# A change to a kernel

A Trainium2 kernel in raw Bass. Each change is traced through the code before it is run; then its result is given, and at the end why.

## The inputs

The reference program's inputs, by name, type and shape:

~~~text
x: float32 [12500, 128]
src: int32 [200000]
dst: int32 [200000]
edge_weight1: float32 [200000, 1]
L0_gnn_W1: float32 [256, 256]
L0_gnn_b1: float32 [256]
L0_gnn_W2: float32 [512, 128]
L0_gnn_b2: float32 [128]
L1_gnn_W_in: float32 [128, 128]
L1_gnn_b_in: float32 [128]
L1_gnn_Wq: float32 [2, 128, 128]
L1_gnn_bq: float32 [2, 128]
L1_gnn_Wk: float32 [2, 128, 128]
L1_gnn_bk: float32 [2, 128]
L1_gnn_Wv: float32 [2, 128, 128]
L1_gnn_bv: float32 [2, 128]
L1_gnn_We: float32 [2, 1, 128]
L1_gnn_Wskip: float32 [2, 128, 128]
L1_gnn_bskip: float32 [2, 128]
L1_gnn_Wbeta: float32 [2, 384, 1]
L1_gnn_bn_gamma: float32 [2, 128]
L1_gnn_bn_beta: float32 [2, 128]
~~~

## The kernel

This version passes the check below. Parts that the changes do not touch are left out, as marked.

~~~python
from contextlib import ExitStack, contextmanager
import concourse.bass as bass
from concourse import mybir
ALU = mybir.AluOpType
ACT = mybir.ActivationFunctionType
AX_X = mybir.AxisListType.X
F32 = mybir.dt.float32
I32 = mybir.dt.int32
P = 128
N = 12500
E = 200000
D = 128
HID = 256
HEADS = 4
C = D // HEADS
LAYERS = 2
EPS = 1e-5
BIG = 1e30
NB = -(-N // P)
NP = NB * P
CH = 32
GR = 4
KG = CH // GR
STEPS = -(-(-(-E // P) + NB - 1) // (P)) * P
STEPS = STEPS if STEPS % (2 * CH) == 0 else STEPS + CH
NC_ = STEPS // CH
PAIRS = NC_ // 2
SJ = STEPS // P
HALVES = ((0, SJ // 2), (SJ // 2, SJ))
RW = 3 * P + 2
GB = 7
NG = NB // GB
GN = GB * P
QW = D + HEADS
AW = HEADS * (C + 2)
MW = D + 1
RING = 2 * CH
# ... lines 38 to 45 left out
EARLY = 8
SUM_BANKS = 4
# ... lines 48 to 50 left out
class Chain:
    def __init__(self, eng, sem):
        self.eng, self.sem, self.base, self.n = eng, sem, 0, 0
    def link(self, ins):
        self.n += 1
        ins.then_inc(self.sem, 1)
        self.eng.wait_ge(self.sem, self.base + self.n)
    def mark(self, ins):
        self.n += 1
        ins.then_inc(self.sem, 1)
        return self.n
    def need(self, mark):
        self.eng.wait_ge(self.sem, self.base + mark)
# ... lines 64 to 72 left out
def room(nc, phase):
    with ExitStack() as ctx:
        def sb(name, shape, dt=F32):
            return ctx.enter_context(nc.sbuf_tensor(f"{phase}_{name}", shape, dt))
        def psum(name, shape):
            return ctx.enter_context(nc.psum_tensor(f"{phase}_{name}", shape, F32))
        sems = []
        def sem(name):
            sems.append(nc.alloc_semaphore(f"{phase}_{name}"))
            return sems[-1]
# ... lines 83 to 87 left out
def bc(ap, dim, shape):
    return ap.unsqueeze(dim).to_broadcast(shape)
def declare(nc, t, ctx):
    def dram(name, shape, dt=F32):
        return nc.dram_tensor(name, shape, dt, kind="Internal").ap()
    def sb(name, shape, dt=F32):
        return ctx.enter_context(nc.sbuf_tensor(name, shape, dt))
# ... lines 95 to 99 left out
    t.end_d = dram("last_step_group_of_block", [NB], I32)
# ... lines 101 to 105 left out
    t.h_d = dram("sage_in", [NP, D])
    t.p_d = dram("sage_hidden_projected", [NP, D])
    t.r_d = dram("sage_own_part", [NP, D])
    t.u_d = dram("sage_own_hidden", [2, P, NP])
    t.g_d = dram("sage_hidden_transposed", [2, P, NP])
    t.z_d = dram("logits_and_x", [NP, D])
# ... lines 112 to 117 stand in the diff
    t.ident = sb("identity", [P, P])
    t.minus = sb("minus_partition", [P, 1])
# ... lines 120 to 122 left out
def declare_sums(nc, t, ctx):
    t.acc = ctx.enter_context(nc.sbuf_tensor("sums", [P, NB * AW], F32))
def setup_phase(nc, t, x, edge_rows, last_dst):
    with room(nc, "setup") as (sb, psum, sem):
# ... lines 127 to 133 left out
        part = sb("part", [P, 1])
# ... lines 135 to 153 left out
        need = sb("need", [SJ, P], I32)
# ... lines 155 to 173 left out
        ps = psum("ps_turn", [P, 4, 512])
# ... lines 175 to 184 left out
        with nc.Block() as block:
            @block.sync
            def _(sp):
                with nc.allow_non_contiguous_dma("small tables"):
                    sp.dma_start(lastd[:, :], last_dst.partition_broadcast(P)).then_inc(last_in, 16)
# ... lines 190 to 212 left out
            def _(pool):
                pool.iota(t.iota[:, :], [[1, P]], 0, 0, allow_small_or_imprecise_dtypes=True).then_inc(iotas, 1)
                pool.iota(part[:, :], [[0, 1]], 0, 1, allow_small_or_imprecise_dtypes=True).then_inc(iotas, 1)
# ... lines 216 to 218 left out
                pool.iota(first[:, :], [[P, SJ]], 1 - NB, 0, allow_small_or_imprecise_dtypes=True).then_inc(iotas, 1)
# ... lines 220 to 344 left out
            def _(act):
                def copies(n):
                    for j in range(*HALVES[n]):
# ... lines 348 to 350 left out
                        act.activation(srec_i[:, P * j:P * j + P], ps[:, j % 4, RK * P:4 * P], ACT.Copy).then_inc(copied, 1)
# ... lines 352 to 376 left out
    last = NG // 2 - 1
# ... lines 378 to 459 left out
class OwnHidden:
# ... lines 461 to 465 left out
        self.hT = sb("own_hT", [P, SPAN])
# ... lines 467 to 469 left out
        self.w_in, self.turned, self.copied, self.made, self.taken = (
            sem(f"own_{k}") for k in ("w_in", "turned", "copied", "made", "taken"))
# ... lines 472 to 497 left out
    def scalar(self, act, turn):
# ... lines 499 to 510 left out
        if not (isinstance(n, int) and n == 0):
# ... lines 512 to 515 left out
            for c in range(2):
                act.activation(self.out[:, b, c, :], self.psH[:, c, :], ACT.Identity,
                               bias=self.b1s[:, c:c + 1]).then_inc(self.taken, 1)
# ... lines 519 to 524 left out
class OwnOutput:
# ... lines 526 to 532 left out
        self.ps = psum("ps_own_out", [P, 512])
        self.w_in, self.ones_ready, self.made, self.taken = (sem(f"own_{k}") for k in ("w_in", "ones_ready", "made", "taken"))
# ... lines 535 to 540 left out
    def tensor(self, pe, turn):
# ... lines 542 to 545 left out
        if not (isinstance(n, int) and n >= SPANS):
# ... lines 547 to 549 left out
            for j in range(2):
                at = self.ps[:, D * j:D * j + D]
# ... lines 552 to 575 left out
def sage_edges(nc, t, table, src_cols, tag, own, weight, bias):
    with room(nc, tag) as (sb, psum, sem):
        own = own(t, weight, bias, sb, psum, sem)
# ... lines 579 to 584 left out
        need = sb("need", [1, STEPS // EARLY], I32)
# ... lines 586 to 588 left out
        ps = psum("ps_sums", [P, SUM_BANKS * 512])
# ... lines 590 to 595 left out
        with nc.Block() as block:
# ... lines 597 to 658 left out
            def _(act):
                def release(c, k):
# ... lines 661 to 666 left out
                    act.wait_ge(sel_built, KG * c + k + 1)
                    act.sem_inc(sel_ready, 1)
                def build(c, h, k, used):
                    if used is not None:
                        act.wait_ge(sums_ready, KG * used + k + 1)
                    lo = h * CH + k * GR
                    for i in range(GR):
                        act.activation(sel[:, lo + i, :], t.iota[:, :], ACT.Abs,
                                       bias=rel[:, bass.ds(c * CH + (k * GR + i), 1)], scale=-1.0).then_inc(away_ready, 1)
# ... lines 676 to 702 left out
            def _(dve):
                chain = Chain(dve, chain_v)
                def flush(block, b):
# ... lines 706 to 708 left out
                    dve.memset(ps[:, b * 512:b * 512 + MW], 0.0).then_inc(bank_free, 1)
                own.vector(dve)
                dve.memset(msg[:, :].rearrange("p (s w) -> p s w", w=MW)[:, :, D:MW], 1.0).then_inc(ones_set, 1)
                for b in range(SUM_BANKS):
                    dve.memset(ps[:, b * 512:b * 512 + MW], 0.0).then_inc(bank_free, 1)
# ... lines 714 to 721 left out
            def _(pe):
                places = [pe.alloc_register(f"{tag}_slot{i}") for i in range(CH // 2)]
                banks = [pe.alloc_register(f"{tag}_bank{i}") for i in range(CH // 2)]
# ... lines 725 to 729 left out
                def chunk_sums(g, h):
                    c2 = g * 4 + 2 * h
                    for k in range(KG):
                        q = k // (KG // 2)
                        if k % (KG // 2) == 0:
                            at = loaded(places, slot, (c2 + q) * (CH // 2), RING - 1)
                            to = loaded(banks, bank, (c2 + q) * (CH // 2), SUM_BANKS - 1)
                        pe.wait_ge(sel_ready, g * (2 * KG) + (h * KG + k + 1))
# ... lines 738 to 754 left out
def sage_dense(nc, t, w1, w2):
    with room(nc, "sage_dense") as (sb, psum, sem):
# ... lines 757 to 766 left out
        psP = psum("ps_proj", [P, 1024])
        w_in, mean_ready, turned, copied, hid_made, both_ready, hid_ready, out_made, nbr_ready, inv_ready, chain_v = (
            sem(k) for k in ("w_in", "mean_ready", "turned", "copied", "hid_made", "both_ready", "hid_ready", "out_made",
# ... lines 770 to 773 left out
        with nc.Block() as block:
            @block.sync
            def _(sp):
# ... lines 777 to 780 left out
                sp.dma_start(w1s[:, :], w1[P:2 * P, :]).then_inc(w_in, 16)
                sp.dma_start(w2s[:, :, :], w2[HID:2 * HID, :].rearrange("(c k) o -> k c o", k=P)).then_inc(w_in, 16)
# ... lines 783 to 798 left out
            def _(dve):
                chain = Chain(dve, chain_v)
                def average(n):
# ... lines 802 to 808 left out
                    dve.tensor_tensor(mean[:, n % 2, :, :], a[:, :, 0:D], bc(iv, 2, [P, GB, D]), ALU.mult).then_inc(mean_ready, 1)
                def add_own(n):
                    dve.wait_ge(hid_made, n + 1)
                    dve.wait_ge(own_in[n % 2], 16 * (n // 2) + 16)
                    for c in range(2):
                        if n >= 1:
                            dve.wait_ge(hid_ready, 2 * n - 1 + c)
                        dve.tensor_tensor(both[:, c, :], psH[:, c, 0:GN], own[:, n % 2, c, :], ALU.add).then_inc(both_ready, 1)
# ... lines 817 to 823 left out
            def _(pe):
# ... lines 825 to 848 left out
                pe.wait_ge(w_in, 32)
# ... lines 850 to 858 left out
            def _(act):
                def copy(n):
# ... lines 861 to 863 left out
                    act.activation(aT[:, n % 2, :], psT[:, 0:GN], ACT.Copy).then_inc(copied, 1)
                def rectify(n):
# ... lines 866 to 868 left out
                    for c in range(2):
                        act.wait_ge(both_ready, 2 * n + c + 1)
                        act.activation(hid[:, n % 2, c, :], both[:, c, :], ACT.Relu).then_inc(hid_ready, 1)
                def take(n):
# ... lines 873 to 875 left out
                    act.activation(nbr[:, n % 2, :, :], psP[:, 0:GN].rearrange("p (j d) -> p j d", d=D), ACT.Copy).then_inc(nbr_ready, 1)
                copy(0)
                for n in range(NG + 1):
                    if n + 1 < NG:
                        copy(n + 1)
                    if n < NG:
                        rectify(n)
# ... lines 883 to 900 stand in the diff
    with room(nc, "output") as (sb, psum, sem):
        ws = sb("ws", [P, KVW])
        bs = sb("bs", [P, KVW])
        web = sb("web", [P, D])
        tmp = sb("tmp", [P, D])
        win = sb("win", [P, D])
        bin_ = sb("bin", [P, 1])
        y = sb("y", [P, 3, GB, D])
        e = sb("e", [P, GB, D])
        top = sb("top", [P, NB])
        down = sb("down", [P, NB])
        tot = sb("tot", [P, NB])
        lse = sb("lse", [P, NB])
        stats = sb("stats", [P, GB, 6])
        mv = sb("mv", [P, 2, GB, 2])
        var = sb("var", [P, NB])
        rstd = sb("rstd", [P, NB])
        away = sb("away", [P, NB])
        half = sb("half", [P, 2, GB])
# ... lines 920 to 926 stand in the diff
        psP = psum("ps_proj", [P, 4, 512])
        w_in, w_ready, mean_ready, y_ready, down_ready, exp_done, tot_ready, lse_ready, z_ready, var_ready = (
            sem(k) for k in ("w_in", "w_ready", "mean_ready", "y_ready", "down_ready", "exp_done", "tot_ready", "lse_ready",
                             "z_ready", "var_ready"))
        ln_ready, hn_ready, turned, copied, win_done, res_ready, proj_ready, qkv_ready, z_out, chain_v, chain_p = (
# ... lines 932 to 942 stand in the diff
            @block.sync
            def _(sp):
                def load(n):
                    if n >= 3:
                        sp.wait_ge(z_ready, n - 2)
                        sp.wait_ge(exp_done, n - 2)
# ... lines 949 to 955 stand in the diff
                load(2)
                for i in range(NG + 2):
# ... lines 958 to 960 left out
                    if i + 3 < NG:
                        load(i + 3)
# ... lines 963 to 976 stand in the diff
            def _(pool):
                chain = Chain(pool, chain_p)
                link = chain.link
                def mean(n):
                    pool.tensor_tensor(z_of(n), z_of(n), bc(per_block(t.inv, n), 2, [P, GB, D]), ALU.mult).then_inc(mean_ready, 1)
# ... lines 982 to 1004 left out
            def _(dve):
                chain = Chain(dve, chain_v)
                link = chain.link
                def logits(n):
                    dve.wait_ge(mean_ready, n + 1)
                    dve.wait_ge(r_in[n % 3], 16 * (n // 3) + 16)
# ... lines 1011 to 1014 left out
                def moments(n):
# ... lines 1016 to 1025 left out
                    link(dve.tensor_copy(bits[:, :], per_block(var, n).bitcast(I32)))
                    dve.tensor_scalar(per_block(rstd, n).bitcast(I32), bits[:, :], -0.5, ROOT_BITS,
# ... lines 1028 to 1045 stand in the diff
                    if i == 2:
                        dve.wait_ge(w_ready, 1)
                    if i < NG:
                        moments(i)
                    if i >= 2:
                        if i < NG:
                            dve.wait_ge(z_ready, i + 1)
                        for part in range(len(QUADS)):
                            take(i - 2, part)
# ... lines 1055 to 1057 left out
            def _(pe):
# ... lines 1059 to 1065 left out
                def into(n):
                    pe.wait_ge(copied, n + 1)
                    if n >= 1:
                        pe.wait_ge(res_ready, n)
                    for lo, hi in SPLIT:
                        last = pe.matmul(psW[:, lo:hi], win[:, :], hT[:, n % 2, lo:hi], start=True, stop=True)
                    last.then_inc(win_done, 1)
                def project(n, part):
# ... lines 1074 to 1084 stand in the diff
                for i in range(NG + 2):
                    if 0 <= i - 1 < NG:
# ... lines 1087 to 1096 left out
            def _(act):
                def exponentials(n, lo, hi):
# ... lines 1099 to 1101 left out
                    for j in range(lo, hi):
                        at = n * GB + j
                        last = act.activation(e[:, j, :], y[:, n % 3, j, :], ACT.Exp, bias=down[:, at:at + 1],
                                              accum_out=tot[:, at:at + 1])
                    if hi == GB:
                        last.then_inc(exp_done, 1)
                def apply(n):
# ... lines 1109 to 1111 left out
                    for j in range(GB):
                        at = n * GB + j
                        last = act.activation(hn[:, n % 2, j, :], z_of(n)[:, j, :], ACT.Relu, bias=away[:, at:at + 1],
                                              scale=rstd[:, at:at + 1])
                    last.then_inc(hn_ready, 1)
                def copy(n):
                    act.wait_ge(turned, n + 1)
                    if n >= 2:
                        act.wait_ge(win_done, n - 1)
# ... lines 1121 to 1130 stand in the diff
                    if 0 <= i - 1 < NG:
                        apply(i - 1)
# ... lines 1133 to 1142 left out
def chunk(g, half):
    return g * 2 + half, half, g
# ... lines 1145 to 1150 stand in the diff
ADDS = (0, 7, 14, 20, 26, CH)
PAIRS_OF = ((0, 4), (4, 7), (7, 10), (10, 13), (13, KP))
def conv_edges(nc, t, tag):
    with room(nc, tag) as (sb, psum, sem):
        HR = HEADS * CH
        kv = sb("kv", [P, RING, 2 * D])
# ... lines 1157 to 1185 left out
        psC = psum("ps_sums", [P, BANKS, 512])
        psM = psum("ps_small", [P, 512])
        rows = psM[0:HR, 0:P]
        psEnds = psM[0:HEADS, P:P + 2 * CH]
        psSides = psM[0:HR, 192:192 + 2 * CH]
        psFac = psM[:, 256:256 + HEADS]
        psExp = psM[:, 264:264 + HR]
# ... lines 1193 to 1198 stand in the diff
        sel_ready, selT_ready, awayT_ready, place_used, q_ready, q_used = (
            sem(k) for k in ("sel_ready", "selT_ready", "awayT_ready", "place_used", "q_ready", "q_used"))
# ... lines 1201 to 1205 left out
        def sums_of(h, step):
            w = (step % PAIR) * AW
# ... lines 1208 to 1213 stand in the diff
            @block.sync
            def _(sp):
                flat = t.place_d.rearrange("c n -> (c n)")
                steps = t.b_d.rearrange("c n -> (c n)")
                def places(c, h, g, q):
                    sp.wait_ge(place_used, 4 * c + q + 1)
                    sp.dma_start(place[:, q % 2, :], flat[bass.ds(c * (CH * P) + q * (2 * GR * P), 2 * GR * P)]
                                 .partition_broadcast(P)).then_inc(place_in[q % 2], 16)
                for g in range(PAIRS):
                    for h in range(2):
# ... lines 1224 to 1234 left out
                        sp.dma_start(stp[:, h, :, :], t.step_d[bass.ds(c * CH, CH), :].partition_broadcast(HEADS)).then_inc(wd_in[h], 16)
# ... lines 1236 to 1240 left out
            def _(pool):
                with pool.Fori(0, PAIRS) as g:
                    for h in range(2):
                        c = g * 2 + h
                        pool.wait_ge(src_in[h], 16 * g + 16)
                        for k in range(KG):
                            pool.wait_ge(sums_ready, KP * c + 2 * k + 2)
                            pool.sem_inc(go_p, 1)
                            for i in range(GR):
                                j = k * GR + i
                                pool.indirect_dma_start(
                                    kv[:, h * CH + j, :], None, t.kv_d,
                                    bass.IndirectOffsetOnAxis(ap=src[:, h, j:j + 1], axis=0)).then_inc(gathered[h * KG + k], 16)
            @block.vector
            def _(dve):
                chain = Chain(dve, chain_v)
                link, mark, need = chain.link, chain.mark, chain.need
                regs = [dve.alloc_register(f"{tag}_sumblock{i}") for i in range(CH // 2)]
                for s, n in ((scored, 2), (wd_used, 2), (blk_used, 2), (q_used, 2), (ps_used, 2)):
# ... lines 1260 to 1266 stand in the diff
                    dve.wait_ge(q_ready, KG * c + k + 1 + SELG)
                    dve.wait_ge(gathered[h * KG + k], 16 * GR * g + 16 * GR)
                    return mark(dve.tensor_tensor(keys, query(k)[:, :, :, 0:D], keys, ALU.mult))
                def score_sum(a, k):
                    c, h, g = a
                    return mark(dve.tensor_reduce(score[:, h, :, k * GR:k * GR + GR].rearrange("p h i -> p i h"),
                                                  slots(h, k)[:, :, 0:D].rearrange("p i (h c) -> p i h c", h=HEADS),
                                                  AX_X, ALU.add))
                def edge_term(a, k):
# ... lines 1276 to 1279 left out
                    dve.tensor_tensor(qwe[:, :, k * GR:k * GR + GR].rearrange("p h (b s) -> p b s h", s=2),
                                      query(k)[:, :, :, D:QW], bc(w, 3, [P, 2, 2, HEADS]), ALU.mult).then_inc(q_used, 1)
                def scores(a, k):
                    m = multiply(a, k)
                    edge_term(a, k)
                    need(m)
# ... lines 1286 to 1306 left out
                def softmax(b, fill):
# ... lines 1308 to 1310 left out
                    dve.wait_ge(q_used, KG * c + KG + 2)
# ... lines 1312 to 1314 left out
                    dve.tensor_tensor(near, near, bc(wd[:, h, 1, :], 1, [P, HEADS, CH]), ALU.add).then_inc(scored, 1)
# ... lines 1316 to 1341 left out
                    at = blocks_of(b, 0)
# ... lines 1343 to 1354 left out
                    dve.tensor_tensor(below[:, :], rows, top[:, :], ALU.subtract).then_inc(below_ready, 1)
# ... lines 1356 to 1369 left out
                def stages(a, b):
                    c, h, g = b
                    before = [None]
                    def add(step, at):
# ... lines 1374 to 1380 left out
                        acc = t.acc[:, bass.ds(at[step % (CH // 2)] * AW, AW)]
                        ins = dve.tensor_tensor(acc, acc, sums_of(h, step), ALU.add)
                        if step % PAIR < PAIR - 1:
                            before[0] = mark(ins)
# ... lines 1385 to 1389 left out
                    at = softmax(b, fill)
                    weigh(b, 0)
                    before[0] = rescaled(b, at)
                    for k in range(1, KG):
                        weigh(b, k)
                    for k in range(NEAR, KG):
# ... lines 1396 to 1399 left out
                        for step in range(lo, hi):
                            if step == CH // 2:
                                at = blocks_of(b, 1)
                            add(step, at)
# ... lines 1404 to 1411 stand in the diff
                    stages(chunk(g + 1, 1), chunk(g + 1, 0))
                stages(None, chunk(PAIRS - 1, 1))
            @block.tensor
            def _(pe):
# ... lines 1416 to 1418 left out
                def loaded():
                    return [pe.snap(r, min_val=0, max_val=NB - 1) for r in regs]
# ... lines 1421 to 1427 left out
                def queries(a, k, at):
                    c, h, g = a
                    pe.wait_ge(selT_ready, KG * c + k + 1)
                    pe.wait_ge(q_used, KG * c + k + 1)
                    for i in range(GR):
                        last = pe.matmul(psQ[:, 2 * (k % 2) + i // 2, (i % 2) * QW:(i % 2) * QW + QW],
# ... lines 1434 to 1436 left out
                def sums(b, lo, hi):
                    c, h, g = b
                    for j in range(lo, hi):
                        k = j // (GR // PAIR)
                        if j % (GR // PAIR) == 0:
                            pe.wait_ge(pv_ready, KG * c + k + 1)
                            pe.wait_ge(sel_ready, KG * c + k + 1)
# ... lines 1444 to 1448 left out
                def stages(a, b, following):
                    c, h, g = b
                    at = loaded()
                    pe.wait_ge(scored, c + 1 + 2)
                    pe.sem_inc(go_t, 1)
                    pe.transpose(rows, score[:, h, :, :].rearrange("p h t -> p (h t)"), t.ident[:, :]).then_inc(rows_ready, 1)
                    if a is not None:
                        queries(a, 1, at)
# ... lines 1457 to 1464 left out
                    if a is not None:
                        queries(a, 2, at)
# ... lines 1467 to 1472 left out
                    for k in range(NEAR, KG):
                        if a is not None:
                            if k == KG // 2:
                                at = blocks_of(a, 1)
                            queries(a, k, at)
# ... lines 1478 to 1488 stand in the diff
                    stages(chunk(g + 1, 0), chunk(g, 1), chunk(g + 1, 1))
                    stages(chunk(g + 1, 1), chunk(g + 1, 0), chunk(g + 2, 0))
# ... lines 1491 to 1494 left out
            def _(act):
                act.sem_inc(place_used, 2)
                act.sem_inc(rel_used, 2)
                def select(b, k):
# ... lines 1499 to 1502 left out
                    for i in range(GR):
                        j = k * GR + i
                        act.activation(sel[:, k % SELG, i, :], t.iota[:, :], ACT.Abs, bias=rel[:, h, j:j + 1],
                                       scale=-1.0).then_inc(away_ready, 1)
                    act.wait_ge(away_ready, CH * c + GR * k + GR)
                    act.activation(sel[:, k % SELG, :, :], sel[:, k % SELG, :, :], ACT.Relu, bias=1.0,
# ... lines 1509 to 1511 left out
                def select_turned(a, k):
# ... lines 1513 to 1516 left out
                    act.wait_ge(q_ready, KG * c + k + 1)
                    act.activation(selT[:, k % SELG, :], place[:, q % 2, (k % 2) * GR * P:(k % 2 + 1) * GR * P], ACT.Abs,
                                   bias=t.minus[:, 0:1]).then_inc(awayT_ready, 1)
                    act.wait_ge(awayT_ready, KG * c + k + 1)
# ... lines 1521 to 1556 left out
def conv_after(nc, t, layer, a, out):
    final = layer == LAYERS - 1
    with room(nc, f"after{layer}") as (sb, psum, sem):
        web = sb("web", [P, D])
# ... lines 1561 to 1565 left out
        gamma, beta, var, std, mul, shift = (sb(k, [P, 1]) for k in ("gamma", "beta", "var", "std", "mul", "shift"))
        stats = sb("stats", [P, 2 * NG, 6])
# ... lines 1568 to 1574 stand in the diff
        wide = sb("wide", [P, GB, HEADS, C])
        xrT = sb("xrT", [P, 3, GN])
        outT = sb("outT", [P, 3, GN])
        gate = sb("gate", [P, GN])
        if not final:
            ws = sb("ws", [P, KVW])
            bs = sb("bs", [P, KVW])
            pweb = sb("pweb", [P, D])
            tmp = sb("tmp", [P, D])
        ps = psum("ps", [P, 4 * 1024])
        psX, psO, psL = ps[:, 0:GN], ps[:, 1024:1024 + GN], ps[:, 2048:2048 + GN]
        psP = ps[:, 0:2048].rearrange("p (b w) -> p b w", w=512)
        full4 = [P, GB, HEADS, C]
        w_in, p_in, w_ready, p_ready, front_ready, out_ready, skip_ready, xr_ready, turned, copied = (
            sem(k) for k in ("w_in", "p_in", "w_ready", "p_ready", "front_ready", "out_ready", "skip_ready", "xr_ready",
# ... lines 1590 to 1593 left out
        rel_ready, new_ready, proj_ready, qkv_ready, back_turned, lifted, res_ready, h_out, chain_v, chain_p = (
            sem(k) for k in ("rel_ready", "new_ready", "proj_ready", "qkv_ready", "back_turned", "lifted", "res_ready",
                             "h_out", "chain_v", "chain_p"))
        h_in = [sem(f"h_in{n}") for n in range(NG)]
        x_in = [sem(f"x_in{n}") for n in range(NG if final else 0)]
        stored = [sem(f"stored{b}") for b in range(3 if final else 2)]
# ... lines 1600 to 1603 left out
        def x_of(n):
            return t.acc[:, n * GB * AW:n * GB * AW + GN]
        def skip_of(n):
            return t.qreg[:, n * GN:(n + 1) * GN].rearrange("p (j d) -> p j d", d=D)
# ... lines 1608 to 1611 left out
        with nc.Block() as block:
            @block.sync
            def _(sp):
                def load(n):
                    sp.dma_start(hT[:, columns(n)], t.hT_d[:, columns(n)]).then_inc(h_in[n], 16)
                sp.dma_start(web[:, :], a["L1_gnn_We"][layer].rearrange("a d -> (a d)").partition_broadcast(P)).then_inc(w_in, 16)
                sp.dma_start(wskip[:, :], a["L1_gnn_Wskip"][layer]).then_inc(w_in, 16)
                sp.dma_start(wbeta[:, :], a["L1_gnn_Wbeta"][layer].rearrange("(k d) a -> d (k a)", k=3),
                             allow_slow_non_contiguous=True).then_inc(w_in, 16)
                sp.dma_start(bskip[:, :], a["L1_gnn_bskip"][layer].rearrange("(d a) -> d a", a=1),
                             allow_slow_non_contiguous=True).then_inc(w_in, 16)
                load(0)
                load(1)
# ... lines 1625 to 1631 stand in the diff
                    for n in range(NG):
                        sp.dma_start(skip_of(n), rows_of(t.z_d, n)).then_inc(x_in[n], 16)
                    for n in range(NG):
                        sp.wait_ge(res_ready, n + 1)
                        sp.dma_start(rows_of(out, n), outT[:, n % 3, :].rearrange("p (j d) -> p j d", d=D)).then_inc(stored[n % 3], 16)
                else:
                    for i in range(NG + 1):
                        if i < NG:
                            sp.wait_ge(new_ready, i + 1)
                            sp.dma_start(t.hT_d[:, columns(i)], hT[:, columns(i)]).then_inc(h_out, 16)
                        if i >= 1:
                            n = i - 1
                            sp.wait_ge(qkv_ready, 4 * n + 4)
                            sp.dma_start(rows_of(t.kv_d, n), kv[:, n % 2, :, :]).then_inc(stored[n % 2], 16)
# ... lines 1646 to 1649 left out
            def _(dve):
                chain = Chain(dve, chain_v)
                link = chain.link
                def front(n):
# ... lines 1654 to 1660 left out
                    dve.tensor_tensor(made[:, n % 2, :, :, :], g[:, :, 2 * HEADS:AW].rearrange("p j (h c) -> p j h c", h=HEADS),
                                      bc(r, 3, full4), ALU.mult).then_inc(front_ready, 1)
# ... lines 1663 to 1667 left out
                def moments(n):
                    dve.wait_ge(x_ready, n + 1)
                    part = min(GN, N - n * GN) // 2
                    for k in range(2):
                        last = dve.bn_stats(stats[:, 2 * n + k, :], x_of(n)[:, k * part:(k + 1) * part])
# ... lines 1673 to 1675 left out
                dve.wait_ge(w_in, 96)
                link(dve.tensor_tensor(wcols[:, 0:1], wbeta[:, 0:1], wbeta[:, 2:3], ALU.add))
                link(dve.tensor_tensor(wcols[:, 1:2], wbeta[:, 1:2], wbeta[:, 2:3], ALU.subtract))
# ... lines 1679 to 1685 stand in the diff
                    if each(0, NG, i - 1):
                        gated(i - 1)
# ... lines 1688 to 1697 left out
                def new(n):
                    dve.wait_ge(rel_ready, n + 1)
# ... lines 1700 to 1713 stand in the diff
                    dve.wait_ge(lifted, n + 1)
                    if n >= 3:
                        dve.wait_ge(stored[n % 3], 16 * (n // 3))
                    dve.tensor_tensor(outT[:, n % 3, :], skip_of(n).rearrange("p j d -> p (j d)"),
                                      ps[:, 1024 * (n % 2):1024 * (n % 2) + GN], ALU.add).then_inc(res_ready, 1)
                new(0)
                for i in range(NG):
                    if i + 1 < NG:
                        new(i + 1)
                    if final:
                        result(i)
                    else:
                        if i == 0:
                            dve.wait_ge(p_ready, 1)
                        for part in range(len(QUADS)):
                            take(i, part)
            @block.gpsimd
            def _(pool):
# ... lines 1732 to 1743 left out
                pool.wait_ge(w_in, 96)
# ... lines 1745 to 1757 left out
            def _(pe):
                def skip(n):
# ... lines 1760 to 1762 left out
                    for lo, hi in SPLIT:
                        last = pe.matmul(psX[:, lo:hi], wskip[:, :], hT[:, n * GN + lo:n * GN + hi], start=True, stop=True)
                    last.then_inc(skip_ready, 1)
                def turn(n):
# ... lines 1767 to 1769 left out
                    for j in range(GB):
                        last = pe.transpose(psO[:, P * j:P * j + P], made[:, n % 2, j, :, :].rearrange("p h c -> p (h c)"),
# ... lines 1772 to 1781 left out
                    last.then_inc(logit_ready, 1)
                def project(n, part):
# ... lines 1784 to 1794 stand in the diff
                    if n >= 2:
                        pe.wait_ge(res_ready, n - 1)
                    for j in range(GB):
                        at = 1024 * (n % 2) + P * j
                        last = pe.transpose(ps[:, at:at + P], hT[:, n * GN + P * j:n * GN + P * j + P], t.ident[:, :])
                    last.then_inc(back_turned, 1)
                pe.wait_ge(w_in, 96)
                pe.wait_ge(w_ready, 1)
# ... lines 1803 to 1809 left out
                if not final:
                    pe.wait_ge(p_ready, 1)
                for n in range(NG):
                    if final:
# ... lines 1814 to 1818 left out
            def _(act):
                def enter(n):
# ... lines 1821 to 1823 left out
                    act.activation(xrT[:, n % 3, :], psX, ACT.Identity, bias=bskip[:, 0:1]).then_inc(xr_ready, 1)
# ... lines 1825 to 1837 left out
                act.wait_ge(w_in, 96)
                act.wait_ge(w_ready, 1)
# ... lines 1840 to 1854 left out
def lay_out(inputs):
# ... lines 1856 to 1865 left out
    rows = dst.reshape(STEPS, P)
# ... lines 1867 to 1876 left out
    a.update(x=x, edge_rows=rec, last_dst=np.ascontiguousarray(rows[:, P - 1]),
             src_cols=np.ascontiguousarray(src.reshape(STEPS, P).T))
# ... lines 1879 to 1889 left out
        for layer in range(LAYERS):
# ... lines 1891 to 1904 left out
~~~

## The check

Each version is built for the chip and then run in the instruction-level simulator with its race detector on. The run must end, and the outputs must be finite and agree with the reference within bounds. A version can fail by a data race, a semaphore race, a deadlock, NaN or inf, wrong values, a read of memory that it has not written, or a refusal by the build. The simulator fills memory that was never written with NaN and refuses most reads of bytes that still belong to an earlier tile.

## Change 1, to the kernel above

~~~diff
--- before.py
+++ after.py
@@ -112,6 +112,9 @@
     t.hT_d = dram("conv_in_transposed", [P, NP])
     t.kv_d = dram("key_value", [NP, 2 * D])
     t.qreg = sb("query_table", [P, NB * QW])
+    t.hT = t.qreg[:, NB * (QW - D):]
+    t.wq = sb("query_weights", [P, QW])
+    t.bq = sb("query_bias", [P, QW])
     t.inv = sb("inverse_degree", [P, NB])
     t.lift = sb("softmax_shift", [P, NB])
     t.iota = sb("iota_row", [P, P])
@@ -883,18 +886,18 @@
                     if n >= 1:
                         take(n - 1)
 SCALE = float(C) ** -0.5
-KVW = QW + 2 * D
+KVW = 2 * D
 QUADS = ((0, 2), (2, 4), (4, 6), (6, GB))
-def project_weights(sp, w_in, ws, bs, web, a, layer):
-    for lo, name in ((0, "q"), (QW, "k"), (QW + D, "v")):
-        sp.dma_start(ws[:, lo:lo + D], a[f"L1_gnn_W{name}"][layer]).then_inc(w_in, 16)
-        sp.dma_start(bs[:, lo:lo + D], a[f"L1_gnn_b{name}"][layer].partition_broadcast(P)).then_inc(w_in, 16)
+def project_weights(sp, t, w_in, ws, bs, web, a, layer):
+    for w, b, lo, name in ((t.wq, t.bq, 0, "q"), (ws, bs, 0, "k"), (ws, bs, D, "v")):
+        sp.dma_start(w[:, lo:lo + D], a[f"L1_gnn_W{name}"][layer]).then_inc(w_in, 16)
+        sp.dma_start(b[:, lo:lo + D], a[f"L1_gnn_b{name}"][layer].partition_broadcast(P)).then_inc(w_in, 16)
     sp.dma_start(web[:, :], a["L1_gnn_We"][layer].rearrange("a d -> (a d)").partition_broadcast(P)).then_inc(w_in, 16)
-def edge_query_weights(dve, link, ws, bs, web, tmp):
-    for w in (ws, bs):
+def edge_query_weights(dve, t, link, web, tmp):
+    for w in (t.wq, t.bq):
         link(dve.tensor_tensor(tmp[:, :], w[:, 0:D], web[:, :], ALU.mult))
         link(dve.tensor_reduce(w[:, D:QW], tmp[:, :].rearrange("p (h c) -> p h c", h=HEADS), AX_X, ALU.add))
-    return dve.tensor_scalar(bs[:, 0:QW], bs[:, 0:QW], SCALE, None, ALU.mult)
+    return dve.tensor_scalar(t.bq[:, :], t.bq[:, :], SCALE, None, ALU.mult)
 ROOT_BITS = float(0x5F3759DF)
 ROOT_STEPS = 3
 def output_project(nc, t, a):
@@ -920,7 +923,6 @@
         bits = sb("bits", [P, GB])
         hn = sb("hn", [P, 2, GB, D])
         hT = sb("hT", [P, 2, GN])
-        res = sb("res", [P, 3, GN])
         kv = sb("kv", [P, 2, GB, 2 * D])
         psT = psum("ps_turn", [P, 1024])
         psW = psum("ps_win", [P, 1024])
@@ -932,11 +934,14 @@
             sem(k) for k in ("ln_ready", "hn_ready", "turned", "copied", "win_done", "res_ready", "proj_ready", "qkv_ready",
                              "z_out", "chain_v", "chain_p"))
         kv_out = [sem(f"kv_out{b}") for b in range(2)]
-        r_in, res_out = ([sem(f"{k}{b}") for b in range(3)] for k in ("r_in", "res_out"))
+        r_in = [sem(f"r_in{b}") for b in range(3)]
+        res_out = sem("res_out")
         def z_of(n):
             return t.acc[:, n * GB * MW:(n + 1) * GB * MW].rearrange("p (j w) -> p j w", w=MW)[:, :, 0:D]
         def x_of(n):
             return t.qreg[:, n * GN:(n + 1) * GN].rearrange("p (j d) -> p j d", d=D)
+        def res_of(n):
+            return t.hT[:, n * GN:(n + 1) * GN]
         def per_block(table, n):
             return table[:, n * GB:(n + 1) * GB]
         with nc.Block() as block:
@@ -949,7 +954,7 @@
                     sp.dma_start(y[:, n % 3, :, :], block_rows(t.r_d)[:, n * GB:(n + 1) * GB, :]).then_inc(r_in[n % 3], 16)
                 load(0)
                 load(1)
-                project_weights(sp, w_in, ws, bs, web, a, 0)
+                project_weights(sp, t, w_in, ws, bs, web, a, 0)
                 sp.dma_start(win[:, :], a["L1_gnn_W_in"]).then_inc(w_in, 16)
                 sp.dma_start(bin_[:, :], a["L1_gnn_b_in"].rearrange("(k a) -> k a", a=1),
                              allow_slow_non_contiguous=True).then_inc(w_in, 16)
@@ -963,14 +968,13 @@
                     if 0 <= i - 1 < NG:
                         n = i - 1
                         sp.wait_ge(res_ready, n + 1)
-                        sp.dma_start(t.hT_d[:, n * GN:(n + 1) * GN], res[:, n % 3, :]).then_inc(res_out[n % 3], 16)
+                        sp.dma_start(t.hT_d[:, n * GN:(n + 1) * GN], res_of(n)).then_inc(res_out, 16)
                     if 0 <= i - 2 < NG:
                         n = i - 2
                         sp.wait_ge(qkv_ready, 4 * n + 4)
                         sp.dma_start(block_rows(t.kv_d)[:, n * GB:(n + 1) * GB, :], kv[:, n % 2, :, :]).then_inc(kv_out[n % 2], 16)
                 sp.wait_ge(z_out, 16 * NG)
-                for b in range(3):
-                    sp.wait_ge(res_out[b], 16 * len(range(b, NG, 3)))
+                sp.wait_ge(res_out, 16 * NG)
                 for b in range(2):
                     sp.wait_ge(kv_out[b], 16 * len(range(b, NG, 2)))
             @block.gpsimd
@@ -1028,18 +1032,15 @@
                                       ALU.mult, ALU.add).then_inc(var_ready, 1)
                 def take(n, part):
                     lo, hi = QUADS[part]
-                    ps = psP[:, 2 * (part % 2):2 * (part % 2) + hi - lo, :]
-                    rows = t.qreg[:, n * GB * QW:(n + 1) * GB * QW].rearrange("p (j w) -> p j w", w=QW)[:, lo:hi, :]
+                    rows = psP[:, part, 0:(hi - lo) * KVW].rearrange("p (j w) -> p j w", w=KVW)
                     dve.wait_ge(proj_ready, 4 * n + part + 1)
                     if part == 0 and n >= 2:
                         dve.wait_ge(kv_out[n % 2], 16 * (n // 2))
-                    dve.scalar_tensor_tensor(rows, ps[:, :, 0:QW], SCALE, bc(bs[:, 0:QW], 1, [P, hi - lo, QW]),
-                                             ALU.mult, ALU.add)
-                    dve.tensor_tensor(kv[:, n % 2, lo:hi, :], ps[:, :, QW:KVW], bc(bs[:, QW:KVW], 1, [P, hi - lo, 2 * D]),
+                    dve.tensor_tensor(kv[:, n % 2, lo:hi, :], rows, bc(bs[:, :], 1, [P, hi - lo, KVW]),
                                       ALU.add).then_inc(qkv_ready, 1)
                 logits(0)
                 dve.wait_ge(w_in, 144)
-                edge_query_weights(dve, link, ws, bs, web, tmp).then_inc(w_ready, 1)
+                edge_query_weights(dve, t, link, web, tmp).then_inc(w_ready, 1)
                 for i in range(NG + 2):
                     if i + 1 < NG:
                         logits(i + 1)
@@ -1074,11 +1075,11 @@
                     lo, hi = QUADS[part]
                     m = 4 * n + part
                     pe.wait_ge(res_ready, n + 1)
-                    if m >= 2:
-                        pe.wait_ge(qkv_ready, m - 1)
+                    if n >= 1:
+                        pe.wait_ge(qkv_ready, m - 3)
                     for j in range(lo, hi):
-                        last = pe.matmul(psP[:, 2 * (part % 2) + j - lo, 0:KVW], res[:, n % 3, P * j:P * j + P], ws[:, :],
-                                         start=True, stop=True)
+                        last = pe.matmul(psP[:, part, (j - lo) * KVW:(j - lo + 1) * KVW], res_of(n)[:, P * j:P * j + P],
+                                         ws[:, :], start=True, stop=True)
                     last.then_inc(proj_ready, 1)
                 pe.wait_ge(w_in, 144)
                 pe.wait_ge(w_ready, 1)
@@ -1121,10 +1122,7 @@
                     act.activation(hT[:, n % 2, :], psT[:, 0:GN], ACT.Copy).then_inc(copied, 1)
                 def enter(n):
                     act.wait_ge(win_done, n + 1)
-                    if n >= 3:
-                        act.wait_ge(res_out[n % 3], 16 * (n // 3))
-                        act.wait_ge(proj_ready, 4 * (n - 2))
-                    act.activation(res[:, n % 3, :], psW[:, 0:GN], ACT.Relu, bias=bin_[:, 0:1]).then_inc(res_ready, 1)
+                    act.activation(res_of(n), psW[:, 0:GN], ACT.Relu, bias=bin_[:, 0:1]).then_inc(res_ready, 1)
                 exponentials(0, 0, GB)
                 act.wait_ge(w_in, 144)
                 for i in range(NG + 1):
@@ -1145,6 +1143,11 @@
 PAIR = 2
 KP = CH // PAIR
 BANKS = 3
+OWN = 3
+FIRST_OWN = -(-CH // OWN)
+OWN_STEP = -(-(-(-NB // OWN) - FIRST_OWN) // KG)
+OWN_PARTS = [tuple(min(FIRST_OWN + i * OWN_STEP, -(-NB // OWN)) for i in (k, k + 1)) for k in range(KG)]
+assert NB * AW % KG == 0 and OWN * QW <= 512
 SELG = 4
 NEAR = 3
 DEN = D - 2 * HEADS
@@ -1193,6 +1196,7 @@
         rel_in, wd_in, blk_in, src_in, place_in = (
             [sem(f"{k}{h}") for h in range(2)] for k in ("rel_in", "wd_in", "blk_in", "src_in", "place_in"))
         gathered = [sem(f"gathered{k}") for k in range(2 * KG)]
+        own_made, own_taken = sem("own_made"), sem("own_taken")
         go_v, go_p, go_t, chain_v = (sem(k) for k in ("go_v", "go_p", "go_t", "chain_v"))
         scored, wd_used, rel_used, blk_used, away_ready = (
             sem(k) for k in ("scored", "wd_used", "rel_used", "blk_used", "away_ready"))
@@ -1208,6 +1212,9 @@
             return psC[:, (KP * h + step // PAIR) % BANKS, w:w + AW]
         def query(k):
             return psQ[:, 2 * (k % 2):2 * (k % 2) + 2, 0:2 * QW].rearrange("p b (s w) -> p b s w", s=2)
+        def own_queries(part):
+            n = min(OWN, NB - part * OWN)
+            return psC[:, part % BANKS, 0:n * QW].rearrange("p (j w) -> p j w", w=QW), n
         def slots(h, k):
             return kv[:, h * CH + k * GR:h * CH + k * GR + GR, :]
         with nc.Block() as block:
@@ -1260,7 +1267,6 @@
                     dve.sem_inc(s, n)
                 link(dve.memset(fromleft[:, :], -BIG))
                 link(dve.memset(fromright[:, :], -BIG))
-                link(dve.memset(t.acc[:, :], 0.0))
                 def multiply(a, k):
                     c, h, g = a
                     keys = slots(h, k)[:, :, 0:D].rearrange("p (b s) d -> p b s d", s=2)
@@ -1404,8 +1410,20 @@
                             if step == lo and a is not None:
                                 need(m)
                                 score_sum(a, k)
+                def take_queries(lo, hi):
+                    for part in range(lo, hi):
+                        made, n = own_queries(part)
+                        rows = t.qreg[:, part * OWN * QW:(part * OWN + n) * QW].rearrange("p (j w) -> p j w", w=QW)
+                        dve.wait_ge(own_made, part + 1)
+                        dve.scalar_tensor_tensor(rows, made, SCALE, bc(t.bq[:, :], 1, [P, n, QW]),
+                                                 ALU.mult, ALU.add).then_inc(own_taken, 1)
+                piece = NB * AW // KG
+                take_queries(0, FIRST_OWN)
                 for k in range(KG):
+                    cleared = mark(dve.memset(t.acc[:, k * piece:(k + 1) * piece], 0.0))
                     scores(chunk(0, 0), k)
+                    take_queries(*OWN_PARTS[k])
+                need(cleared)
                 stages(chunk(0, 1), chunk(0, 0))
                 for g in range(PAIRS - 1):
                     stages(chunk(g + 1, 0), chunk(g, 1))
@@ -1478,11 +1496,24 @@
                         sums(b, *PAIRS_OF[k - NEAR])
                     if following is not None:
                         queries(following, 0, blocks_of(following, 0))
+                def make_queries(lo, hi):
+                    for part in range(lo, hi):
+                        made, n = own_queries(part)
+                        if part >= BANKS:
+                            pe.wait_ge(own_taken, part - BANKS + 1)
+                        for j in range(n):
+                            at = (part * OWN + j) * P
+                            last = pe.matmul(made[:, j, :], t.hT[:, at:at + P], t.wq[:, :], start=True, stop=True)
+                        last.then_inc(own_made, 1)
+                make_queries(0, FIRST_OWN)
                 at = blocks_of(chunk(0, 0), 0)
+                pe.wait_ge(own_taken, FIRST_OWN)
                 for k in range(KG):
                     if k == KG // 2:
                         at = blocks_of(chunk(0, 0), 1)
                     queries(chunk(0, 0), k, at)
+                    make_queries(*OWN_PARTS[k])
+                pe.wait_ge(own_taken, OWN_PARTS[-1][1])
                 queries(chunk(0, 1), 0, blocks_of(chunk(0, 1), 0))
                 stages(chunk(0, 1), chunk(0, 0), chunk(1, 0))
                 for g in range(PAIRS - 2):
@@ -1568,7 +1599,7 @@
         mv = sb("mv", [P, 2])
         rden = sb("rden", [P, 2, GB, HEADS])
         edge = sb("edge", [P, 2, GB, HEADS])
-        hT = sb("hT", [P, NP])
+        hT = sb("hT", [P, NP]) if final else t.hT
         work = sb("work", [P, 4, GN])
         made = work[:, 0:2, :].rearrange("p b (j h c) -> p b j h c", h=HEADS, c=C)
         kv = work[:, :, :].rearrange("p (b k) n -> p b (k n)", b=2).rearrange("p b (j d) -> p b j d", j=GB)
@@ -1625,7 +1656,7 @@
                 sp.dma_start(gamma[:, :], a["L1_gnn_bn_gamma"][layer].rearrange("(d a) -> d a", a=1)).then_inc(w_in, 16)
                 sp.dma_start(beta[:, :], a["L1_gnn_bn_beta"][layer].rearrange("(d a) -> d a", a=1)).then_inc(w_in, 16)
                 if not final:
-                    project_weights(sp, p_in, ws, bs, pweb, a, layer + 1)
+                    project_weights(sp, t, p_in, ws, bs, pweb, a, layer + 1)
                 for n in range(2, NG):
                     load(n)
                 if final:
@@ -1679,7 +1710,7 @@
                 dve.tensor_copy(wall[:, :, :], bc(wcols[:, :], 2, [P, 2, P])).then_inc(w_ready, 1)
                 if not final:
                     dve.wait_ge(p_in, 112)
-                    edge_query_weights(dve, link, ws, bs, pweb, tmp).then_inc(p_ready, 1)
+                    edge_query_weights(dve, t, link, pweb, tmp).then_inc(p_ready, 1)
                 for i in range(NG + 2):
                     if i + 2 < NG:
                         front(i + 2)
@@ -1700,14 +1731,11 @@
                     dve.tensor_tensor(hT[:, columns(n)], xrT[:, n % 3, :], hT[:, columns(n)], ALU.add).then_inc(new_ready, 1)
                 def take(n, part):
                     lo, hi = QUADS[part]
-                    banks = psP[:, 2 * (part % 2):2 * (part % 2) + hi - lo, :]
-                    rows = t.qreg[:, n * GB * QW:(n + 1) * GB * QW].rearrange("p (j w) -> p j w", w=QW)[:, lo:hi, :]
+                    rows = psP[:, part, 0:(hi - lo) * KVW].rearrange("p (j w) -> p j w", w=KVW)
                     dve.wait_ge(proj_ready, 4 * n + part + 1)
                     if part == 0 and n >= 2:
                         dve.wait_ge(stored[n % 2], 16 * (n // 2))
-                    dve.scalar_tensor_tensor(rows, banks[:, :, 0:QW], SCALE, bc(bs[:, 0:QW], 1, [P, hi - lo, QW]),
-                                             ALU.mult, ALU.add)
-                    dve.tensor_tensor(kv[:, n % 2, lo:hi, :], banks[:, :, QW:KVW], bc(bs[:, QW:KVW], 1, [P, hi - lo, 2 * D]),
+                    dve.tensor_tensor(kv[:, n % 2, lo:hi, :], rows, bc(bs[:, :], 1, [P, hi - lo, KVW]),
                                       ALU.add).then_inc(qkv_ready, 1)
                 def result(n):
                     dve.wait_ge(back_turned, n + 1)
@@ -1784,11 +1812,11 @@
                     lo, hi = QUADS[part]
                     m = 4 * n + part
                     pe.wait_ge(new_ready, n + 1)
-                    if m >= 2:
-                        pe.wait_ge(qkv_ready, m - 1)
+                    if n >= 1:
+                        pe.wait_ge(qkv_ready, m - 3)
                     for j in range(lo, hi):
-                        last = pe.matmul(psP[:, 2 * (part % 2) + j - lo, 0:KVW], hT[:, n * GN + P * j:n * GN + P * j + P],
-                                         ws[:, :], start=True, stop=True)
+                        last = pe.matmul(psP[:, part, (j - lo) * KVW:(j - lo + 1) * KVW],
+                                         hT[:, n * GN + P * j:n * GN + P * j + P], ws[:, :], start=True, stop=True)
                     last.then_inc(proj_ready, 1)
                 def turn_back(n):
                     pe.wait_ge(new_ready, n + 1)
~~~

### Trace

1. Hunks in order.
   - Declarations: `t.hT` becomes a view of `t.qreg`; `t.wq` and `t.bq` are new and persistent.
   - Weights: KVW goes from 388 to 256; q weights go to `t.wq`/`t.bq`.
   - output_project: `res` and its three `res_out` semaphores go. `res_of(n)` is a slice of `t.hT`, with a single `res_out`. `take` and `project` use one bank per part. `enter` loses two waits.
   - conv_edges: `own_made`, `own_taken`, `own_queries` on psC, a piecewise `t.acc` memset, `take_queries`, `make_queries`.
   - conv_after: `hT` is `t.hT` when not final; `take` and `project` change as above.

2. Sizes. NB=98, NP=12544, QW=132, AW=136, GN=896, NG=14. `t.qreg` is 98*132=12936 wide. `t.hT` starts at 98*4=392 and is 12544 wide, exactly NP. `res_of(13)` ends at 12544 of hT, in bounds.

3. Weights. `project_weights` issues 6+1 DMAs, 112, matching `dve.wait_ge(p_in, 112)`. With `win` and `bin_` it is 144, matching `w_in`. Every call passes `t`. `t.wq[:, D:QW]` is written by the linked reduce, and `t.bq` is scaled after both links. Both are written in output or after-0, before conv_edges reads them across the phase end.

4. Space. wq and bq add 1056 bytes per partition; ws and bs shrink by 1056, and `res` frees 10752. The non-final after-phase loses a 50176-byte hT. The final one gains 1056 but never held ws, bs, pweb and tmp (4128 bytes), so it stays below the old non-final one. The conv_edges total cannot be formed from the printed lines; its growth is 1056.

5. Projection banks. QUADS are (0,2),(2,4),(4,6),(6,7); 2*256=512 fp32 fills one 2 KiB bank, and the last part uses 256. Bank `part` was last used by m-4, read by the take that raises `qkv_ready` to m-3. For n=0 there is no wait: four distinct banks. For n=1 part 0, m=4, the wait is 1. Last: n=13, part 3, m=55, wait 52. Two start=True matmuls share a bank on disjoint columns with no accumulation; the Trainium skill's PSUM page says `first_mm` clears bits and not data, so the first result survives.

6. conv_after banks. Does n=0 without a wait hit psX or psO? psP is the same 0:2048 as before. Old parts 0 and 1 already wrote banks 0 to 3 behind `new_ready` alone. Parts 2 and 3 now enter two of those banks behind that same wait, and their earlier users are the same.

7. Removed `enter` waits. `res_out[n % 3]` and `proj_ready` protected a 3-slot ring. Each block now has its own columns, so no reuse exists. The single `res_out` is waited only at 16*NG=224, the sum of all DMAs, so no partial count can stand in for one transfer.

8. Does `res_of(n)` overwrite live `x_of` data? `x_of(n)` is qreg 896n to 896n+896; `res_of(n)` is 896n+392 to 896n+1288. It covers the tail of `x_of(n)` and the first 392 columns of `x_of(n+1)`. The old `take(i-2)` reached 924(i-1) and had `dve.wait_ge(z_ready, i + 1)` in front. Now ACT writes instead. For n=0 it writes 392 to 1288, so block 1's x must already be read.

9. What orders that? `enter(n)` waits `win_done`, which follows `copied`, `turned`, `hn_ready` and `apply(n)`. `apply(n)` waits in left-out lines, presumably on the Pool's normalisation of block n. If the Pool adds x of block n+1 before normalising block n, the chain covers it. The Pool's loop (lines 982 to 1004) and ACT's tail are left out, so this stays unproved either way; it is the main residual risk.

10. Query parts. ceil(98/3)=33 parts; FIRST_OWN=11, OWN_STEP=ceil(22/8)=3. OWN_PARTS run (11,14),(14,17),...,(29,32),(32,33). Part 32 holds 2 blocks. 3*132=396 fits one bank. 13328/8=1666 divides evenly, so the clears cover all of acc.

11. In-place writes. Part p writes qreg up to 396(p+1), or the end. Unread hT begins at 392+384(p+1) once `own_made` is p+1. p=0: 396 against 776. p=15: 6336 against 6536. p=31: 12672 against 12680, 8 columns spare. p=32: everything is consumed. `own_made` rides on the last matmul of the part, and matmuls complete in program order, so `dve.wait_ge(own_made, part + 1)` closes this.

12. psC reuse. Part p uses bank p%3 after `own_taken` reaches p-2, so part p-3 is read. The first `sums` come after `pe.wait_ge(own_taken, OWN_PARTS[-1][1])`, 33. No collision.

13. Do early queries read unmade rows? `queries(chunk(0, 0), ...)` runs after `own_taken` 11, i.e. blocks 0 to 32. STEPS budgets block-aligned steps, so 32 steps reach few blocks (about 16 steps per block). DVE then writes parts 11 and up, from column 4356, away from blocks 0 to 32. chunk(0,1) waits for 33.

14. Deadlock. PE k=0: queries, then parts 11, 12, 13 wait for 9, 10, 11, which are met. DVE k=0 runs scores, then takes 11 to 13. PE k=1: queries come before part 14, which waits for 12; DVE reaches that after scores(0), whose queries(0) is already issued. PE k=2 needs q_used 3, from edge_term(0). At k=7, part 32 waits for 30, met after take group 6. No cycle.

15. acc clearing. Each memset is marked on the chain, and `need(cleared)` waits for the eighth before `stages` adds. In-order DVE completion covers the first seven. The printed accesses to acc are `add`s inside `stages`.

16. Operands. stt takes PSUM `made` and SBUF `bq`, one PSUM input, writing SBUF. The matmul has lhsT [128,128] and rhs [128,132], fp32 in PSUM. All are legal.

17. After-0 residency. `load` fills `t.hT` from `hT_d` after the queries are spent; `skip_of` touches qreg only in the final layer, where hT is separate. The updated hT stays in SBUF for the next conv.

18. Weighing. The tightest new access, the in-place query table, holds by 8 columns with `own_made`. The one open place is `enter` against the reads of `x_of(n+1)`, where an unordered access would be a data race; the printed lines do not show one. The forecast is a pass, with a race as the main alternative.

Verdict before the run: it passes the check (chance of passing: 67 in 100).

### Result

The version passed the check. It also gave the right result on a Trainium2 chip.

## Why change 1 passed

A near version failed with a data race:

~~~text
RaceCondition: Single-core race (core 0)
READ(conv0_kv) without proper synchronization with prior op WRITE(conv0_kv) which is DVE instruction #1216, but this READ is only synchronized with DVE instructions through #1215.
Prior Instruction I-24930 : DVE TensorTensor wait:S[conv0_gathered7]>=64 out=[dt.float32@conv0_kv_set+7168:[[16384, 128], [256, 4], [1, 128]]] in=[dt.float32@conv0_ps_query_set+1024:[[2048, 128], [512, 2], [132, 2], [1, 128]], dt.float32@conv0_kv_set+7168:[[16384, 128], [256, 4], [1, 128]]] op=AluOpType.mult  update:S[conv0_chain_v]++1
[cut]
~~~

From that version to this one:

~~~diff
--- before.py
+++ after.py
@@ -1421,8 +1421,8 @@
                 take_queries(0, FIRST_OWN)
                 for k in range(KG):
-                    last = dve.memset(t.acc[:, k * piece:(k + 1) * piece], 0.0)
+                    cleared = mark(dve.memset(t.acc[:, k * piece:(k + 1) * piece], 0.0))
                     scores(chunk(0, 0), k)
                     take_queries(*OWN_PARTS[k])
-                link(last)
+                need(cleared)
                 stages(chunk(0, 1), chunk(0, 0))
                 for g in range(PAIRS - 1):
~~~

`Chain` counts calls: `link` and `mark` raise `self.n` when called, while the semaphore rises when the instruction runs. So a mark's number is right only if calls follow program order.

The passing lines keep that: `cleared = mark(dve.memset(...))` is numbered before the marks of `scores`. `need(cleared)` then waits for the eighth clear without adding to the count.

The near version called `link(last)` after the loop, which put an increment on the k=7 memset, ahead of that trip's `multiply`. If the multiply's mark is m, the memset already lifts the chain to m, and `need(m)` opens before the multiply ends. The message fits: WRITE #1216 waits `conv0_gathered7]>=64` and updates `conv0_chain_v`, which is `multiply` at h=0, k=7, g=0; offset 7168 is slot 28 of 256 columns. The reader, synchronised only through #1215, is likely `score_sum` at k=7; the message does not name it.

The rule comes from the code of `Chain` and the message. The Trainium skill's VectorE page says a DVE read after write needs a semaphore but that one intervening DVE op removes the measured staleness. `edge_term` intervenes, so chip harm in the near version is open (not run).

The trace in hindsight. Step 15 closed the acc clear with `need(cleared)` but never tested whether the new marks keep the chain's numbering in program order, which is what the near version broke. Its "In-order DVE completion covers the first seven" is not needed: every clear is marked, and the last trip's `need(m)`, numbered just after the eighth clear, already waits for as many increments as the printed lines have issued by then.

Step 13 leans on "about 16 steps per block", which is only an average (200000 edges fill 1563 steps, and 1563/98 is about 16; STEPS with its padding is 1664, and 1664/98 is about 17), so it bounds nothing. What blocks the first 32 steps name rests on left-out lines.

Step 9 said "presumably" and left `enter` against `x_of(n+1)` open, on left-out lines. The pass shows no race there in the simulator; the chip run gave right values, which proves no ordering. The other counts recompute, among them 33 parts, 1666 columns and 8 spare.

To carry over. When an instruction is added to a counter chain that numbers marks at call time, check that each increment is attached in program order, before any later mark is taken. An increment attached late to an earlier instruction lets a wait in between open one step early.
